# A change to a kernel

A Trainium2 kernel in raw Bass. Each change is traced through the code before it is run; then its result is given, and at the end why.

## The inputs

From the reference program:

~~~python
kernel_name = 'mk_flamingo_gated_d1_seqx_r8_808dc8'
~~~

The reference program's inputs, by name, type and shape:

~~~text
x: float32 [2, 512, 128]
ctx_1024: float32 [2, 32, 128]
g_xattn: float32 [1]
g_ffn: float32 [1]
L0_xattn_Wq: float32 [128, 128]
L0_xattn_bq: float32 [128]
L0_xattn_Wk: float32 [128, 128]
L0_xattn_bk: float32 [128]
L0_xattn_Wv: float32 [128, 128]
L0_xattn_bv: float32 [128]
L0_xattn_Wo: float32 [128, 128]
L0_ffn_Wg: float32 [8, 128]
L0_ffn_W1: float32 [8, 128, 512]
L0_ffn_b1: float32 [8, 512]
L0_ffn_W2: float32 [8, 512, 128]
L0_ffn_b2: float32 [8, 128]
~~~

## The kernel

This version passes the check below. Parts that the changes do not touch are left out, as marked.

~~~python
from contextlib import ExitStack
import concourse.bass as bass
from concourse import mybir
ALU = mybir.AluOpType
ACT = mybir.ActivationFunctionType
AX = mybir.AxisListType
F32 = mybir.dt.float32
F16 = mybir.dt.float16
BF16 = mybir.dt.bfloat16
LN_EPS = 1e-5
K_SCALE = 16.0
P_LOG_SCALE = 5.545177444479562
# ... lines 13 to 16 left out
W_SCALE = 256.0
H_SCALE = 16.0
MASKED = -3.0e38
def gated_block(nc, x, ctx_in, g_xattn, g_ffn, Wq, bq, Wk, bk, Wv, bv, Wo, Wg, W1, b1, W2, b2, out):
    B, N, D = x.shape
    M = ctx_in.shape[1]
    H = 16
    HD = D // H
    E, _, I = W1.shape
    P = 128
    T = N // P
    G = H * M // P
    HG = H // G
    C = I // P
    VC = HG * HD + HG
    BIAS_ROWS = 33
    MAX_ROWS = 32 + H
    GATE_ROWS = 32 + E
    assert (B, N, D, M, E, I) == (2, 512, 128, 32, 8, 512)
    R_WG, R_B1, R_BQ, R_BK = 0, E, E + E * C, E + E * C + 1
    R_ALL = R_BK + 1
    S = B * E
    with ExitStack() as stack:
        def sb(name, shape, dt):
            return stack.enter_context(nc.sbuf_tensor(name, shape, dt))
        def sem(name):
            return stack.enter_context(nc.semaphore(name))
        bank = [stack.enter_context(nc.psum_tensor(f"bank{i}", [P, 512], F32)) for i in range(8)]
        ones = sb("ones", [P, P], F32)
        ident = sb("ident", [P, P], F32)
        ident_b = sb("ident_b", [P, P], BF16)
        ones33 = sb("ones33", [BIAS_ROWS, P], F16)
        head_mask = sb("head_mask", [P, H], F32)
# ... lines 50 to 56 stand in the diff
        wkvo = sb("wkvo", [P, 3, D], F32)
        wq_sb = sb("wq_sb", [P, D], F32)
        smalls = sb("smalls", [R_ALL, D], F32)
        bv_row = sb("bv_row", [1, D], F32)
        g_row = sb("g_row", [1, 2], F32)
        b2_sb = sb("b2_sb", [GATE_ROWS, D], F32)
        wT = sb("wT", [P, 3, D], F32)
        ctxT = sb("ctxT", [P, B * M], F32)
        ctxT4 = sb("ctxT4", [P, B, HG, M], F32)
        smallT = sb("smallT", [P, R_ALL], F32)
        bq33 = sb("bq33", [P, BIAS_ROWS], F32)
        tanh_g = sb("tanh_g", [P, 2], F32)
        half_gate = sb("half_gate", [P, 2], F32)
        b2_hi = sb("b2_hi", [GATE_ROWS, D], F16)
        b2_lo = sb("b2_lo", [GATE_ROWS, D], F16)
        wo32 = sb("wo32", [P, D], F32)
        wo_hi = sb("wo_hi", [P, D], F16)
        wo_lo = sb("wo_lo", [P, D], F16)
        kT = sb("kT", [P, B, M], F32)
        k_bd = sb("k_bd", [P, B, H, M], F32)
        kq_hi = sb("kq_hi", [P, B, H * M], F16)
        kq_lo = sb("kq_lo", [P, B, H * M], F16)
        bias33 = sb("bias33", [BIAS_ROWS, B, H * M], F16)
        bias_col = sb("bias_col", [P, B, G], F32)
        v32 = sb("v32", [P, B, D], F32)
        vr = sb("vr", [P, B, G, VC], F16)
        v_lo = sb("v_lo", [P, B, G, HG * HD], F16)
# ... lines 84 to 89 left out
        x_hi = sb("x_hi", [P, B, N], F16)
        x_lo = sb("x_lo", [P, B, N], F16)
        maxes = sb("maxes", [P, B, T, H], F32)
        max_hl = sb("max_hl", [P, B, T, MAX_ROWS], BF16)
        maxT = sb("maxT", [MAX_ROWS, B, N], BF16)
        p32 = sb("p32", [P, B, G, N], F32)
        p_hi = sb("p_hi", [P, B, G, N], F16)
        p_lo = sb("p_lo", [P, B, G, N], F16)
        r_den = sb("r_den", [P, B, T, G, HG], F32)
        o32 = xln
        o_hi = sb("o_hi", [P, B, N], F16)
        o_lo = sb("o_lo", [P, B, N], F16)
        x1 = sb("x1", [P, B, T, D], F32)
        zln = xln
        zT = k_bd[:, :, :, :].rearrange("p b h m -> p b (h m)")
        z_hi = sb("z_hi", [P, B, N], F16)
        z_lo = sb("z_lo", [P, B, N], F16)
# ... lines 107 to 119 left out
        gates_hl = sb("gates_hl", [P, B, T, GATE_ROWS], F16)
        gatesT = sb("gatesT", [GATE_ROWS, B, N], F16)
        w_scale = sb("w_scale", [P, I], F32)
        unit = sb("unit", [P, I], F32)
        raw1 = sb("raw1", [P, E, I], F32)
        raw2 = sb("raw2", [P, E, C * D], F32)
        w1_hi = sb("w1_hi", [P, E * I], F16)
# ... lines 127 to 133 stand in the diff
        gated = sb("gated", [P, 2, N], F32)
        accT = sb("accT", [P, B, N], F32)
        out_sb = xln
        ld_x = [sem(f"ld_x{b}") for b in range(B)]
# ... lines 138 to 142 left out
        consts, pool_step, w_step = (sem(n) for n in ("consts", "pool_step", "w_step"))
        wkT_ps, wT_ps, smallT_ps, kT_ps, v_ps, g_ps = (
            sem(n) for n in ("wkT_ps", "wT_ps", "smallT_ps", "kT_ps", "v_ps", "g_ps"))
        ident_done, head_mask_done, bq33_zero, wkT_done, ctxT4_done = (
            sem(n) for n in ("ident_done", "head_mask_done", "bq33_zero", "wkT_done", "ctxT4_done"))
        wT_done, ctxT_done, smallT_done, bq33_done, tanh_done = (
            sem(n) for n in ("wT_done", "ctxT_done", "smallT_done", "bq33_done", "tanh_done"))
        kT_done, kbd_done, kq_ps, bias_row_ps, bias_col_ps = (
            sem(n) for n in ("kT_done", "kbd_done", "kq_ps", "bias_row_ps", "bias_col_ps"))
        kq_hi_done, kq_lo_done, bias_row_done, bias_col_done, v_done, wo_done = (
            sem(n) for n in ("kq_hi_done", "kq_lo_done", "bias_row_done", "bias_col_done", "v_done", "wo_done"))
        dve_step = sem("dve_step")
        xln_done, xT_ps, x_hi_done, x_lo_done = (sem(n) for n in ("xln_done", "xT_ps", "x_hi_done", "x_lo_done"))
        var_done, rstd_done = sem("var_done"), sem("rstd_done")
        scores_ps, max_done, max_split, maxT_ps, maxT_done = (
            sem(n) for n in ("scores_ps", "max_done", "max_split", "maxT_ps", "maxT_done"))
# ... lines 159 to 162 left out
        zln_done, zT_ps, zT_done, z_hi_done, z_lo_done = (
            sem(n) for n in ("zln_done", "zT_ps", "zT_done", "z_hi_done", "z_lo_done"))
# ... lines 165 to 167 left out
        b2_done, b2_ps, acc_begun, gate_ps, gate_done = (
            sem(n) for n in ("b2_done", "b2_ps", "acc_begun", "gate_ps", "gate_done"))
        w1_split, w2_split = sem("w1_split"), sem("w2_split")
        up_ps, gelu_done, hi_dve, hi_act, h_split, down_ps, gated_done, acc_done = (
            sem(n) for n in ("up_ps", "gelu_done", "hi_dve", "hi_act", "h_split", "down_ps", "gated_done", "acc_done"))
# ... lines 173 to 176 left out
        w2_dram = W2.rearrange("e (c p) d -> p e c d", p=P)
        wT_bank = bank[3][:, 0:D].rearrange("p (w d) -> p w d", w=1)
        wvoT_bank = bank[5][:, 0:2 * D].rearrange("p (w d) -> p w d", w=2)
        ctxT_bank = bank[1][:, 0:B * M]
# ... lines 181 to 189 stand in the diff
        scoresT_bank = [bank[4], bank[5]]
        maxT_bank = [bank[7], bank[6]]
# ... lines 192 to 202 stand in the diff
        block = stack.enter_context(nc.Block())
        def part(start, size):
            return slice(start, start + size) if isinstance(start, int) else bass.ds(start, size)
        @block.sync
        def _(sp):
# ... lines 208 to 212 left out
            for e in range(E):
                sp.dma_start(raw1[:, e, :], W1[e]).then_inc(ld_w[e], 16)
# ... lines 215 to 224 left out
        def _(pool):
            gp = nc.gpsimd
            gp.memset(ones[:, :], 1.0).then_inc(pool_step, 1)
            pool.wait_ge(pool_step, 1)
            gp.affine_select(out=ident[:, :], in_=ones[:, :], pattern=[[-1, P]], compare_op=ALU.is_equal, fill=0.0,
                             base=0, channel_multiplier=1).then_inc(ident_done, 1)
            gp.memset(bq33[:, :], 0.0).then_inc(bq33_zero, 1)
            gp.memset(head_mask[:, :], K_SCALE * HD ** -0.5).then_inc(pool_step, 1)
            gp.memset(neg_half[:, :], -0.5).then_inc(pool_step, 1)
            pool.wait_ge(pool_step, 3)
            gp.affine_select(out=head_mask[:, :], in_=head_mask[:, :], pattern=[[-HD, H]], compare_op=ALU.is_ge,
                             fill=0.0, base=0, channel_multiplier=1).then_inc(pool_step, 1)
            pool.wait_ge(pool_step, 4)
            gp.affine_select(out=head_mask[:, :], in_=head_mask[:, :], pattern=[[HD, H]], compare_op=ALU.is_ge,
                             fill=0.0, base=HD - 1, channel_multiplier=-1).then_inc(head_mask_done, 1)
            def rstd_of(n):
                pool.wait_ge(var_done, n + 1)
                gp.tensor_tensor(rstd[:, n % B, :], var_eps[:, n % B, :], neg_half[:, :],
                                 ALU.pow).then_inc(rstd_done, 1)
# ... lines 244 to 264 stand in the diff
            gp.affine_select(out=ident_b[:, :], in_=ones[:, :], pattern=[[-1, P]], compare_op=ALU.is_equal, fill=0.0,
                             base=0, channel_multiplier=1).then_inc(consts, 1)
            gp.affine_select(out=ident_h[:, :], in_=ones[:, :], pattern=[[-1, P]], compare_op=ALU.is_equal, fill=0.0,
                             base=0, channel_multiplier=1).then_inc(consts, 1)
            gp.memset(gates_hl[:, :, :, :], 0.0).then_inc(consts, 1)
            gp.memset(b2_hi[:, :], 0.0).then_inc(consts, 1)
            gp.memset(b2_lo[:, :], 0.0).then_inc(consts, 1)
            gp.iota(expert_no[:, :, :], [[0, T], [1, E]], base=0, channel_multiplier=0,
                    allow_small_or_imprecise_dtypes=True).then_inc(consts, 1)
            gp.memset(w_scale[:, :], W_SCALE).then_inc(pool_step, 1)
            gp.memset(unit[:, :], 1.0).then_inc(pool_step, 1)
            pool.wait_ge(pool_step, 12)
            def split_weights(e):
                pool.wait_ge(ld_w[e], 32)
                for n, (raw, hi, lo, done) in enumerate(((raw1, w1_hi, w1_lo, w1_split),
# ... lines 280 to 296 stand in the diff
                    s = E + 2 * pair + k
                    pool.wait_ge(acc_done, s)
                    pool.wait_ge(gated_done, s + 1)
                    gp.tensor_tensor(accT[:, 1, :], accT[:, 1, :], gated[:, k, :], ALU.add).then_inc(acc_done, 1)
        @block.scalar
        def _(act):
            ac = nc.scalar
# ... lines 304 to 312 left out
            def high_half(dst, src, ready, value, done):
                act.wait_ge(ready, value)
                ac.copy(dst, src).then_inc(done, 1)
            def x_high(b):
# ... lines 317 to 322 stand in the diff
            def exponentials(b, g):
                act.wait_ge(scoresT_ps, b * G + g + 1)
                ac.activation(p32[:, b, g, :], scoresT_bank[g % 2][:, :], ACT.Exp, bias=bias_col[:, b, g:g + 1],
                              scale=1.0 / K_SCALE).then_inc(exp_done, 1)
            def p_high(b, g):
                act.wait_ge(exp_done, b * G + g + 1)
                ac.copy(p_hi[:, b, g, :], p32[:, b, g, :]).then_inc(p_hi_done, 1)
            def o_high(b):
                high_half(o_hi[:, b, :], oT_bank[b][:, :], oT_ps, b + 1, o_hi_done)
            def z_high(b):
                high_half(z_hi[:, b, :], zT_bank[b][:, :], zT_ps, b + 1, z_hi_done)
                act.wait_ge(z_lo_done, b + 1)
                ac.copy(zT[:, b, :], zT_bank[b][:, :]).then_inc(zT_done, 1)
            def router_tanh(b):
                act.wait_ge(gap_done, b + 1)
                ac.activation(th[:, b, :], gap[:, b, :], ACT.Tanh, scale=0.5).then_inc(th_done, 1)
# ... lines 339 to 351 stand in the diff
                for c in range(C):
                    act.wait_ge(up_ps, C * s + c + 1)
                    act.wait_ge(smallT_done, 1)
                    ac.activation(h32[k][:, c, :], up_bank[c][:, :], ACT.Gelu, bias=smallT[:, part(R_B1 + e * C + c, 1)],
                                  scale=1.0 / W_SCALE).then_inc(gelu_done, 1)
                if not isinstance(s, int) or s >= 2:
                    act.wait_ge(down_ps, s - 1)
                act.wait_ge(gelu_done, C * s + C)
                ac.activation(h_hi[:, k, 2:4, :], h32[k][:, 2:4, :], ACT.Copy, scale=H_SCALE).then_inc(hi_act, 1)
            act.wait_ge(wkT_ps, 1)
            ac.copy(wT[:, 0, :], wT_bank[:, 0, :]).then_inc(wkT_done, 1)
            act.wait_ge(kT_ps, 1)
            act.wait_ge(smallT_done, 1)
            ac.activation(kT[:, :, :], kT_bank.rearrange("p (b m) -> p b m", b=B), ACT.Identity,
                          bias=smallT[:, R_BK:R_BK + 1]).then_inc(kT_done, 1)
            x_high(0)
            kq_high(0)
            act.wait_ge(wT_ps, 1)
# ... lines 370 to 416 stand in the diff
            def product(out_, a_hi, a_lo, b_hi, b_lo, start=True, stop=True):
                te.matmul(out_, a_hi, b_hi, start=start, stop=False, skip_group_check=True)
                te.matmul(out_, a_hi, b_lo, start=False, stop=False, skip_group_check=True)
                return te.matmul(out_, a_lo, b_hi, start=False, stop=stop, skip_group_check=True)
            def transpose_x(b):
                pe.wait_ge(xln_done, b + 1)
                for t in range(T):
                    t_ = te.transpose(xT_bank[b][:, t * P:(t + 1) * P], xln[:, b, t, :], ident[:, :])
                t_.then_inc(xT_ps, 1)
            def keys(b):
                pe.wait_ge(kbd_done, b + 1)
                te.matmul(kq_bank[b][:, :], wq_sb[:, :], k_bd[:, b].rearrange("p h m -> p (h m)"), start=True,
                          stop=True).then_inc(kq_ps, 1)
                te.matmul(bias_row_bank[b][0:BIAS_ROWS, :], bq33[:, :], k_bd[:, b].rearrange("p h m -> p (h m)"),
                          start=True, stop=True).then_inc(bias_row_ps, 1)
            def scores(b, *tiles):
                for t in tiles:
                    if t == 0:
                        pe.wait_ge(x_hi_done, b + 1)
                        pe.wait_ge(x_lo_done, b + 1)
                        pe.wait_ge(kq_hi_done, b + 1)
                        pe.wait_ge(kq_lo_done, b + 1)
                        pe.wait_ge(bias_row_done, b + 1)
                    n = b * T + t
                    if n >= 2:
                        pe.wait_ge(max_done, n - 1)
                    rows = slice(t * P, (t + 1) * P)
                    product(scores_bank[n % 2][:, :], x_hi[:, b, rows], x_lo[:, b, rows], kq_hi[:, b, :],
# ... lines 445 to 450 stand in the diff
                    t_ = te.transpose(maxT_bank[b][0:MAX_ROWS, t * P // 2:(t + 1) * P // 2].bitcast(BF16),
                                      max_hl[:, b, t, :], ident_b[:, :])
                t_.then_inc(maxT_ps, 1)
            def scores_transposed(b, *groups):
                for g in groups:
                    n = b * G + g
                    if g == 0:
                        pe.wait_ge(maxT_done, b + 1)
                    if n >= 2:
                        pe.wait_ge(exp_done, n - 1)
                    rows = slice(g * P, (g + 1) * P)
                    product(scoresT_bank[n % 2][:, :], kq_hi[:, b, rows], kq_lo[:, b, rows], x_hi[:, b, :],
                            x_lo[:, b, :], stop=False)
                    te.matmul(scoresT_bank[n % 2][:, :], neg_sel[:, g].rearrange("p h m -> p (h m)"), maxT[:, b, :],
                              start=False, stop=True, skip_group_check=True).then_inc(scoresT_ps, 1)
            def values(b):
                pe.wait_ge(p_hi_done, (b + 1) * G)
                pe.wait_ge(p_lo_done, (b + 1) * G)
                for half in range(2):
                    for u in range(2):
                        t = 2 * half + u
                        rows = slice(t * P, (t + 1) * P)
                        for g in range(G):
                            at = (u * G + g) * VC
                            first = u == 0 and g == 0
                            last = u == 1 and g == G - 1
                            full = pv_bank[half][:, at:at + VC]
                            te.matmul(full, p_hi[:, b, g, rows], vr[:, b, g, :], start=first, stop=False,
                                      skip_group_check=True)
                            te.matmul(full[:, 0:HG * HD], p_hi[:, b, g, rows], v_lo[:, b, g, :], start=False,
                                      stop=False, skip_group_check=True)
                            t_ = te.matmul(full, p_lo[:, b, g, rows], vr[:, b, g, :], start=False, stop=last,
                                           skip_group_check=True)
                    t_.then_inc(pv_ps, 1)
            def transpose_o(b):
                for t in range(T):
                    if t % 2 == 0:
                        pe.wait_ge(o_done, 2 * b + t // 2 + 1)
                    t_ = te.transpose(oT_bank[b][:, t * P:(t + 1) * P], o32[:, b, t, :], ident[:, :])
                t_.then_inc(oT_ps, 1)
            def attention_out(b):
                pe.wait_ge(o_hi_done, b + 1)
                pe.wait_ge(o_lo_done, b + 1)
                for t in range(T):
                    rows = slice(t * P, (t + 1) * P)
                    t_ = product(attn_bank[b][:, rows], o_hi[:, b, rows], o_lo[:, b, rows], wo_hi[:, :], wo_lo[:, :],
                                 start=(t == 0), stop=(t == T - 1))
                t_.then_inc(attn_ps, 1)
            def transpose_z(b):
                pe.wait_ge(zln_done, b + 1)
                for t in range(T):
                    t_ = te.transpose(zT_bank[b][:, t * P:(t + 1) * P], zln[:, b, t, :], ident[:, :])
                t_.then_inc(zT_ps, 1)
            def router(b):
                pe.wait_ge(zT_done, b + 1)
                for t in range(T):
                    t_ = te.matmul(logits_bank[b][:, t * E:(t + 1) * E], zT[:, b, t * P:(t + 1) * P],
                                   smallT[:, R_WG:R_WG + E], start=True, stop=True)
                t_.then_inc(logits_ps, 1)
            def transpose_gates(b):
                pe.wait_ge(gates_done, b + 1)
                pe.wait_ge(z_lo_done, b + 1)
                for t in range(T):
# ... lines 514 to 530 stand in the diff
                        pe.wait_ge(gelu_done, C * s - C + c + 1)
                    cols = part(e * I + c * P, P)
                    product(up_bank[c][:, :], w1_hi[:, cols], w1_lo[:, cols], z_hi[:, b, :],
                            z_lo[:, b, :]).then_inc(up_ps, 1)
            def down(s, e, k):
                if not isinstance(s, int) or s >= 2:
                    pe.wait_ge(gated_done, s - 1)
                for c in range(C):
                    if c % 2 == 0:
                        pe.wait_ge(h_split, 2 * s + c // 2 + 1)
                    cols = part(e * C * D + c * D, D)
                    t_ = product(down_bank[k][:, :], w2_hi[:, cols], w2_lo[:, cols], h_hi[:, k, c, :], h_lo[:, k, c, :],
                                 start=(c == 0), stop=(c == C - 1))
                t_.then_inc(down_ps, 1)
            def up0(e):
                pe.wait_ge(w1_split, e + 1)
                up(e, 0, e)
            def down0(e):
                pe.wait_ge(w2_split, e + 1)
# ... lines 550 to 556 stand in the diff
            pe.wait_ge(ident_done, 1)
            pe.wait_ge(ld_wk, 16)
            te.transpose(wT_bank[:, 0, :], wkvo[:, 0, :], ident[:, :]).then_inc(wkT_ps, 1)
            pe.wait_ge(ld_ctx, 16)
            te.transpose(ctxT_bank, ctx_sb[:, :], ident[0:B * M, 0:B * M])
            pe.wait_ge(ld_small, 64)
            te.transpose(smallT_bank, smalls[:, :], ident[0:R_ALL, 0:R_ALL]).then_inc(smallT_ps, 1)
            pe.wait_ge(wkT_done, 1)
            pe.wait_ge(ctxT_done, 1)
            te.matmul(kT_bank, wT[:, 0, :], ctxT[:, :], start=True, stop=True).then_inc(kT_ps, 1)
# ... lines 567 to 569 left out
            keys(0)
            pe.wait_ge(ld_wvo, 32)
            for w in range(1, 3):
                t_ = te.transpose(wvoT_bank[:, w - 1, :], wkvo[:, w, :], ident[:, :])
            t_.then_inc(wT_ps, 1)
            pe.wait_ge(ld_rows, 48)
            pe.wait_ge(wT_done, 1)
            te.matmul(g_bank, ones[0:1, :], g_row[:, :], start=True, stop=True).then_inc(g_ps, 1)
# ... lines 578 to 605 stand in the diff
            scores(1, 2)
            transpose_o(0)
# ... lines 608 to 663 stand in the diff
        def _(dve):
            ve = nc.vector
            count = [0]
# ... lines 667 to 678 left out
            def normalise(dst, src, b, value, done):
                dve.wait_ge(rstd_done, value)
                for t in range(T):
                    i_ = ve.tensor_scalar(dst[:, b, t, :], src[:, b, t, :], moments[:, b, t, 0:1],
                                          rstd[:, b, t:t + 1], ALU.subtract, ALU.mult)
                i_.then_inc(done, 1)
            def apart(b):
                ve.tensor_tensor(k_bd[:, b], kT[:, b, :].unsqueeze(1).to_broadcast([P, H, M]),
                                 head_mask[:, :].unsqueeze(2).to_broadcast([P, H, M]), ALU.mult).then_inc(kbd_done, 1)
# ... lines 688 to 690 left out
            def x_low(b):
                low_half(x_lo[:, b, :], xT_bank[b][:, :], x_hi[:, b, :], x_hi_done, b + 1).then_inc(x_lo_done, 1)
            def keys_low(b):
                low_half(kq_lo[:, b, :], kq_bank[b][:, :], kq_hi[:, b, :], kq_hi_done, b + 1).then_inc(kq_lo_done, 1)
                dve.wait_ge(bias_row_ps, b + 1)
                link(ve.tensor_copy(bias33[:, b, :], bias_row_bank[b][0:BIAS_ROWS, :]))
                ve.tensor_tensor(bias33[32:33, b, :], bias_row_bank[b][32:33, :], bias33[32:33, b, :],
                                 ALU.subtract).then_inc(bias_row_done, 1)
            def maxima(b, *tiles):
                for t in tiles:
                    n = b * T + t
                    dve.wait_ge(scores_ps, n + 1)
                    ve.tensor_reduce(maxes[:, b, t, :], scores_bank[n % 2][:, :].rearrange("p (h m) -> p h m", h=H),
                                     AX.X, ALU.max).then_inc(max_done, 1)
            def split_maxima(b):
                dve.wait_ge(max_done, T * (b + 1))
# ... lines 707 to 709 left out
            def values():
                dve.wait_ge(v_ps, 1)
                for b in range(B):
                    link(ve.tensor_tensor(
                        v32[:, b, :].rearrange("p (g h d) -> p (g h) d", g=G, h=HG),
                        v_bank[:, b, :].rearrange("p (g h d) -> p (g h) d", g=G, h=HG),
                        group_mask[:, :, :].rearrange("p g h -> p (g h)").unsqueeze(2).to_broadcast([P, H, HD]),
                        ALU.mult))
                    v_ = v32[:, b, :].rearrange("p (g c) -> p g c", g=G)
                    ve.tensor_scalar(vr[:, b, :, HG * HD:VC], group_mask[:, :, :], 1.0 / O_SCALE, None, ALU.mult)
                    link(ve.tensor_copy(vr[:, b, :, 0:HG * HD], v_))
                    i_ = ve.tensor_tensor(v_lo[:, b, :, :], v_, vr[:, b, :, 0:HG * HD], ALU.subtract)
                i_.then_inc(v_done, 1)
            def output_weights():
                dve.wait_ge(tanh_done, 1)
                dve.wait_ge(wT_done, 1)
# ... lines 726 to 741 left out
            def p_low(b, g):
                dve.wait_ge(p_hi_done, b * G + g + 1)
                ve.tensor_tensor(p_lo[:, b, g, :], p32[:, b, g, :], p_hi[:, b, g, :],
                                 ALU.subtract).then_inc(p_lo_done, 1)
            def normalise_heads(b, half):
# ... lines 747 to 750 left out
                ve.tensor_tensor(
                    o32[:, b, 2 * half:2 * half + 2, :].rearrange("p t (g h d) -> p (t g) h d", g=G, h=HG),
                    sums[:, :, 0:HG * HD].rearrange("p u (h d) -> p u h d", h=HG),
                    r_.unsqueeze(3).to_broadcast([P, 2 * G, HG, HD]), ALU.mult).then_inc(o_done, 1)
            def o_low(b):
                low_half(o_lo[:, b, :], oT_bank[b][:, :], o_hi[:, b, :], o_hi_done, b + 1).then_inc(o_lo_done, 1)
            def residual(b):
                dve.wait_ge(attn_ps, b + 1)
                link(ve.scalar_tensor_tensor(
                    out=x1[:, b].rearrange("p t d -> p (t d)"), in0=attn_bank[b][:, :],
                    scalar=1.0 / (O_SCALE * WO_SCALE), in1=x_sb[:, b].rearrange("p t d -> p (t d)"), op0=ALU.mult,
                    op1=ALU.add))
                moments_of(x1, b)
            def z_low(b):
                low_half(z_lo[:, b, :], zT_bank[b][:, :], z_hi[:, b, :], z_hi_done, b + 1).then_inc(z_lo_done, 1)
            def wide(ap):
                return ap.unsqueeze(2).to_broadcast([P, T, E])
            def first_of(b, values_, top, pick):
                link(ve.tensor_reduce(top[:, b, :], values_, AX.X, ALU.max))
                link(ve.tensor_tensor(r_a[:, b], values_, wide(top[:, b, :]), ALU.is_equal))
                link(ve.scalar_tensor_tensor(out=r_b[:, b], in0=r_a[:, b], scalar=-float(E), in1=expert_no[:, :, :],
                                             op0=ALU.mult, op1=ALU.add))
                link(ve.tensor_reduce(least[:, b, :], r_b[:, b], AX.X, ALU.min))
                link(ve.tensor_tensor(pick[:, b], r_b[:, b], wide(least[:, b, :]), ALU.is_equal))
            def choose(b):
# ... lines 776 to 780 left out
                link(ve.scalar_tensor_tensor(out=logits[:, b], in0=pick1[:, b], scalar=MASKED, in1=logits[:, b],
                                             op0=ALU.mult, op1=ALU.add))
                first_of(b, logits[:, b], top2, pick2)
                ve.tensor_tensor(gap[:, b, :], top1[:, b, :], top2[:, b, :], ALU.subtract).then_inc(gap_done, 1)
            def weigh(b):
                dve.wait_ge(th_done, b + 1)
                ve.tensor_scalar(w_1[:, b, :], th[:, b, :], 1.0, half_gate[:, 0:1], ALU.add, ALU.mult)
                link(ve.tensor_scalar(w_2[:, b, :], th[:, b, :], -1.0, half_gate[:, 1:2], ALU.add, ALU.mult))
                ve.tensor_tensor(pick1[:, b], pick1[:, b], wide(w_1[:, b, :]), ALU.mult)
                link(ve.tensor_tensor(pick2[:, b], pick2[:, b], wide(w_2[:, b, :]), ALU.mult))
# ... lines 791 to 794 left out
            def split_hidden(s, k):
                if not isinstance(s, int) or s >= 2:
                    dve.wait_ge(down_ps, s - 1)
                for j in range(2):
                    chunks = slice(2 * j, 2 * j + 2)
                    if j == 0:
                        dve.wait_ge(gelu_done, C * s + 2)
                        ve.tensor_scalar(h_hi[:, k, chunks, :], h32[k][:, chunks, :], H_SCALE, None,
                                         ALU.mult).then_inc(hi_dve, 1)
                        dve.wait_ge(hi_dve, s + 1)
                    else:
                        dve.wait_ge(hi_act, s + 1)
                    ve.scalar_tensor_tensor(out=h_lo[:, k, chunks, :], in0=h32[k][:, chunks, :], scalar=H_SCALE,
# ... lines 808 to 820 stand in the diff
                dve.wait_ge(acc_begun, 1)
                if e >= 1:
                    dve.wait_ge(acc_done, e)
                dve.wait_ge(gated_done, e + 1)
                ve.tensor_tensor(accT[:, 0, :], accT[:, 0, :], gated[:, e % 2, :], ALU.add).then_inc(acc_done, 1)
# ... lines 826 to 837 left out
            ve.tensor_copy(bq33[:, 0:1], smallT[:, R_BQ:R_BQ + 1])
            ve.tensor_copy(bq33[:, 32:33], smallT[:, R_BQ:R_BQ + 1]).then_inc(bq33_done, 1)
# ... lines 840 to 842 left out
            for b in range(B):
                for h in range(HG):
                    i_ = ve.tensor_copy(ctxT4[:, b, h, :], ctxT_bank[:, b * M:(b + 1) * M])
            i_.then_inc(ctxT4_done, 1)
            x_low(0)
            dve.wait_ge(ld_x[1], 16)
            moments_of(x_sb, 1)
            keys_low(0)
            apart(1)
# ... lines 852 to 862 stand in the diff
            normalise_heads(0, 1)
            output_weights()
            maxima(1, 2)
            o_low(0)
            maxima(1, 3)
            split_maxima(1)
            residual(0)
# ... lines 870 to 901 stand in the diff
            with dve.Fori(0, E // 2 - 1) as pair:
                for k in range(2):
                    s, e = E + 2 * pair + k, 2 * pair + k
                    split_hidden(s + 1, 1 - k)
                    gate(s, 1, e, k)
            split_hidden(S - 1, 1)
            gate(S - 2, 1, E - 2, 0)
            finish(0)
            gate(S - 1, 1, E - 1, 1)
# ... lines 911 to 927 left out
~~~

## The check

Each version is built for the chip and then run in the instruction-level simulator with its race detector on. The run must end, and the outputs must be finite and agree with the reference within bounds. A version can fail by a data race, a semaphore race, a deadlock, NaN or inf, wrong values, a read of memory that it has not written, or a refusal by the build. The simulator fills memory that was never written with NaN and refuses most reads of bytes that still belong to an earlier tile.

## Change 1, to the kernel above

~~~diff
--- before.py
+++ after.py
@@ -50,7 +50,7 @@
         group_mask = sb("group_mask", [P, G, HG], F32)
         neg_sel = sb("neg_sel", [MAX_ROWS, G, HG, M], BF16)
         expert_no = sb("expert_no", [P, T, E], F32)
-        pick_expert = sb("pick_expert", [GATE_ROWS, E, P], F16)
+        pick_expert = sb("pick_expert", [GATE_ROWS, E * P], F16)
         ident_h = sb("ident_h", [P, P], F16)
         x_sb = sb("x_sb", [P, B, T, D], F32)
         ctx_sb = sb("ctx_sb", [B * M, D], F32)
@@ -127,7 +127,8 @@
         w1_lo = sb("w1_lo", [P, E * I], F16)
         w2_hi = sb("w2_hi", [P, E * C * D], F16)
         w2_lo = sb("w2_lo", [P, E * C * D], F16)
-        gate_all = [sb("gate_all", [P, E, N], F32), raw1]
+        gate_all = sb("gate_all", [P, E, N], F32)
+        gate_now = gate_all
         h32 = [p32[:, 0], sb("h32", [P, C, N], F32)]
         h_hi = sb("h_hi", [P, 2, C, N], F16)
         h_lo = sb("h_lo", [P, 2, C, N], F16)
@@ -181,9 +182,9 @@
         smallT_bank = bank[1][:, B * M:B * M + R_ALL]
         kT_bank = bank[2][:, 0:B * M]
         g_bank = bank[5][:, 256:258]
-        bias_col_bank = bank[7][:, 0:B * G]
+        bias_col_bank = [bank[5], bank[6]]
         v_bank = bank[0][:, 0:B * D].rearrange("p (b d) -> p b d", b=B)
-        kq_bank = [bank[4], bank[5]]
+        kq_bank = [bank[4], bank[3]]
         bias_row_bank = [bank[6], bank[6]]
         xT_bank = [bank[0], bank[1]]
         scores_bank = [bank[2], bank[3]]
@@ -192,11 +193,11 @@
         pv_bank = [bank[0], bank[1]]
         oT_bank = [bank[6], bank[0]]
         attn_bank = [bank[7], bank[1]]
-        zT_bank = [bank[6], bank[0]]
+        zT_bank = [bank[0], bank[0]]
         logits_bank = [bank[0], bank[1]]
         gatesT_bank = [bank[1], bank[0]]
         b2_bank = [bank[0], bank[1]]
-        gate_bank = [[bank[1], bank[0]], [bank[0], bank[1]]]
+        gate_bank = [bank[1], bank[0]]
         up_bank = [bank[4], bank[5], bank[6], bank[7]]
         down_bank = [bank[2], bank[3]]
         out_bank = [bank[0], bank[1]]
@@ -244,21 +245,21 @@
             rstd_of(0)
             gp.memset(group_mask[:, :, :], 1.0).then_inc(pool_step, 1)
             gp.memset(neg_sel[:, :, :, :], 0.0).then_inc(pool_step, 1)
-            gp.memset(pick_expert[:, :, :], 0.0).then_inc(pool_step, 1)
+            gp.memset(pick_expert[:, :], 0.0).then_inc(pool_step, 1)
             gp.memset(ones33[:, :], 1.0).then_inc(consts, 1)
             pool.wait_ge(pool_step, 7)
             gp.affine_select(out=group_mask[:, :, :], in_=group_mask[:, :, :], pattern=[[0, G], [-M, HG]],
                              compare_op=ALU.is_ge, fill=0.0, base=0, channel_multiplier=1).then_inc(pool_step, 1)
             gp.affine_select(out=neg_sel[:, :, :, :], in_=neg_sel[:, :, :, :], pattern=[[-HG, G], [-1, HG], [0, M]],
                              compare_op=ALU.not_equal, fill=-1.0, base=0, channel_multiplier=1).then_inc(pool_step, 1)
-            gp.affine_select(out=pick_expert[:, :, :], in_=pick_expert[:, :, :], pattern=[[-1, E], [0, P]],
+            gp.affine_select(out=pick_expert[:, :], in_=pick_expert[:, :], pattern=[[-1, E], [0, P]],
                              compare_op=ALU.not_equal, fill=1.0, base=0, channel_multiplier=1).then_inc(pool_step, 1)
             pool.wait_ge(pool_step, 10)
             gp.affine_select(out=group_mask[:, :, :], in_=group_mask[:, :, :], pattern=[[0, G], [M, HG]],
                              compare_op=ALU.is_ge, fill=0.0, base=M - 1, channel_multiplier=-1).then_inc(consts, 1)
             gp.affine_select(out=neg_sel[:, :, :, :], in_=neg_sel[:, :, :, :], pattern=[[-HG, G], [-1, HG], [0, M]],
                              compare_op=ALU.not_equal, fill=-1.0, base=-32, channel_multiplier=1).then_inc(consts, 1)
-            gp.affine_select(out=pick_expert[:, :, :], in_=pick_expert[:, :, :], pattern=[[-1, E], [0, P]],
+            gp.affine_select(out=pick_expert[:, :], in_=pick_expert[:, :], pattern=[[-1, E], [0, P]],
                              compare_op=ALU.not_equal, fill=1.0, base=-32, channel_multiplier=1).then_inc(consts, 1)
             gp.memset(max_hl[:, :, :, :], 0.0).then_inc(consts, 1)
             rstd_of(1)
@@ -280,17 +281,16 @@
                                                          (raw2, w2_hi, w2_lo, w2_split))):
                     gp.tensor_tensor(raw[:, e, :], raw[:, e, :], w_scale[:, :], ALU.mult).then_inc(w_step, 1)
                     pool.wait_ge(w_step, 4 * e + 2 * n + 1)
-                    gp.tensor_copy(hi[:, e * I:(e + 1) * I], raw[:, e, :]).then_inc(w_step, 1)
+                    gp.tensor_tensor(hi[:, e * I:(e + 1) * I], raw[:, e, :], unit[:, :], ALU.mult).then_inc(w_step, 1)
                     pool.wait_ge(w_step, 4 * e + 2 * n + 2)
                     gp.tensor_tensor(lo[:, e * I:(e + 1) * I], raw[:, e, :], hi[:, e * I:(e + 1) * I],
                                      ALU.subtract).then_inc(done, 1)
-            for e in range(4):
+            for e in range(3):
                 split_weights(e)
             rstd_of(2)
-            for e in range(4, 7):
+            for e in range(3, E):
                 split_weights(e)
             rstd_of(3)
-            split_weights(7)
             pool.wait_ge(acc_begun, B)
             with pool.Fori(0, E // 2) as pair:
                 for k in range(2):
@@ -317,6 +317,10 @@
                 high_half(x_hi[:, b, :], xT_bank[b][:, :], xT_ps, b + 1, x_hi_done)
             def kq_high(b):
                 high_half(kq_hi[:, b, :], kq_bank[b][:, :], kq_ps, b + 1, kq_hi_done)
+            def bias_columns(b):
+                act.wait_ge(bias_col_ps, b + 1)
+                ac.activation(bias_col[:, b, :], bias_col_bank[b][:, 0:G], ACT.Copy, bias=P_LOG_SCALE,
+                              scale=1.0 / K_SCALE).then_inc(bias_col_done, 1)
             def max_rows(b):
                 act.wait_ge(maxT_ps, b + 1)
                 ac.copy(maxT[:, b, :], maxT_bank[b][0:MAX_ROWS, 0:N // 2].bitcast(BF16)).then_inc(maxT_done, 1)
@@ -339,13 +343,18 @@
             def gate_rows(b):
                 act.wait_ge(gatesT_ps, b + 1)
                 ac.copy(gatesT[:, b, :], gatesT_bank[b][0:GATE_ROWS, 0:N // 2].bitcast(F16)).then_inc(gatesT_done, 1)
+            def begin_acc(b):
                 act.wait_ge(b2_ps, b + 1)
                 ac.activation(accT[:, b, :], b2_bank[b][:, :], ACT.Copy,
                               scale=1.0 / (GATE_SCALE * B2_SCALE)).then_inc(acc_begun, 1)
-            def spread_gates(b, *experts):
+            def keep_gates(*experts):
                 for e in experts:
-                    act.wait_ge(gate_ps, b * E + e + 1)
-                    ac.copy(gate_all[b][:, e, :], gate_bank[b][e % 2][:, :]).then_inc(gate_done, 1)
+                    act.wait_ge(gate_ps, e + 1)
+                    ac.copy(gate_all[:, e, :], gate_bank[e % 2][:, :]).then_inc(gate_done, 1)
+            def keep_gates1(s, k):
+                act.wait_ge(gated_done, s - 1)
+                act.wait_ge(gate_ps, s + 1)
+                ac.copy(gate_now[:, k, :], gate_bank[0][:, :]).then_inc(gate_done, 1)
             def gelus(s, e, k):
                 if not isinstance(s, int) or s >= 2:
                     act.wait_ge(h_split, 2 * s - 2)
@@ -370,47 +379,47 @@
             ac.copy(wT[:, 1:3, :], wvoT_bank).then_inc(wT_done, 1)
             act.wait_ge(g_ps, 1)
             ac.activation(tanh_g[:, :], g_bank, ACT.Tanh).then_inc(tanh_done, 1)
-            act.wait_ge(bias_col_ps, 1)
-            ac.activation(bias_col[:, :, :], bias_col_bank.rearrange("p (b g) -> p b g", b=B), ACT.Copy,
-                          bias=P_LOG_SCALE, scale=1.0 / K_SCALE).then_inc(bias_col_done, 1)
             x_high(1)
-            kq_high(1)
+            bias_columns(0)
             max_rows(0)
             act.wait_ge(bias_col_done, 1)
             for g in range(G):
                 exponentials(0, g)
                 p_high(0, g)
+                if g == 1:
+                    kq_high(1)
             o_high(0)
+            bias_columns(1)
             max_rows(1)
+            act.wait_ge(bias_col_done, 2)
             for g in range(G):
                 exponentials(1, g)
             z_high(0)
             gelus(0, 0, 0)
             router_tanh(0)
             gelus(1, 1, 1)
+            gelus(2, 2, 0)
             gate_rows(0)
-            spread_gates(0, 0, 1)
+            begin_acc(0)
+            keep_gates(0, 1)
             for g in range(G):
                 p_high(1, g)
-            spread_gates(0, 2, 3)
-            gelus(2, 2, 0)
-            spread_gates(0, 4, 5, 6, 7)
+            keep_gates(2, 3)
             gelus(3, 3, 1)
+            keep_gates(4, 5, 6, 7)
+            gelus(4, 4, 0)
             o_high(1)
-            gelus(4, 4, 0)
+            gelus(5, 5, 1)
+            gelus(6, 6, 0)
             z_high(1)
-            gelus(5, 5, 1)
             router_tanh(1)
+            gelus(7, 7, 1)
             gate_rows(1)
-            act.wait_ge(w1_split, E)
-            spread_gates(1, 0, 1)
-            gelus(6, 6, 0)
-            spread_gates(1, 2, 3)
-            gelus(7, 7, 1)
-            spread_gates(1, 4, 5, 6, 7)
+            begin_acc(1)
             with act.Fori(0, E // 2) as pair:
                 for k in range(2):
                     gelus(E + 2 * pair + k, 2 * pair + k, k)
+                    keep_gates1(E + 2 * pair + k, k)
         @block.tensor
         def _(pe):
             te = nc.tensor
@@ -445,6 +454,12 @@
                             kq_lo[:, b, :], stop=False)
                     te.matmul(scores_bank[n % 2][:, :], ones33[:, :], bias33[:, b, :], start=False, stop=True,
                               skip_group_check=True).then_inc(scores_ps, 1)
+            def bias_columns(b):
+                pe.wait_ge(bias_row_done, b + 1)
+                for g in range(G):
+                    t_ = te.matmul(bias_col_bank[b][:, g:g + 1], bias33[:, b, g * P:(g + 1) * P], ones33[:, 0:1],
+                                   start=True, stop=True)
+                t_.then_inc(bias_col_ps, 1)
             def transpose_max(b):
                 pe.wait_ge(max_split, b + 1)
                 for t in range(T):
@@ -514,17 +529,22 @@
                     t_ = te.transpose(gatesT_bank[b][0:GATE_ROWS, t * P // 2:(t + 1) * P // 2].bitcast(F16),
                                       gates_hl[:, b, t, :], ident_h[:, :])
                 t_.then_inc(gatesT_ps, 1)
+            def b2_sum(b):
                 pe.wait_ge(gatesT_done, b + 1)
                 te.matmul(b2_bank[b][:, :], b2_hi[:, :], gatesT[:, b, :], start=True, stop=False)
                 te.matmul(b2_bank[b][:, :], b2_lo[:, :], gatesT[:, b, :], start=False, stop=True).then_inc(b2_ps, 1)
-            def spread_gates(b, *experts):
+            def spread_gates0(*experts):
                 for e in experts:
                     if e == 1:
-                        pe.wait_ge(acc_begun, b + 1)
+                        pe.wait_ge(acc_begun, 1)
                     elif e > 1:
-                        pe.wait_ge(gate_done, b * E + e - 1)
-                    te.matmul(gate_bank[b][e % 2][:, :], pick_expert[:, e, :], gatesT[:, b, :], start=True,
+                        pe.wait_ge(gate_done, e - 1)
+                    te.matmul(gate_bank[e % 2][:, :], pick_expert[:, e * P:(e + 1) * P], gatesT[:, 0, :], start=True,
                               stop=True).then_inc(gate_ps, 1)
+            def spread_gates1(s, e):
+                pe.wait_ge(gate_done, s)
+                te.matmul(gate_bank[0][:, :], pick_expert[:, part(e * P, P)], gatesT[:, 1, :], start=True,
+                          stop=True).then_inc(gate_ps, 1)
             def up(s, b, e):
                 for c in range(C):
                     if not isinstance(s, int) or s >= 1:
@@ -550,7 +570,6 @@
                 down(e, e, e % 2)
             def transpose_out(b):
                 pe.wait_ge(acc_done, (b + 1) * E)
-                pe.wait_ge(gate_done, B * E)
                 for t in range(T):
                     t_ = te.transpose(out_bank[b][:, t * P:(t + 1) * P], accT[:, b, t * P:(t + 1) * P], ident[:, :])
                 t_.then_inc(out_ps, 1)
@@ -578,28 +597,20 @@
             pe.wait_ge(consts, 11)
             pe.wait_ge(kT_done, 1)
             scores(0, 0, 1, 2, 3)
-            pe.wait_ge(tanh_done, 1)
-            pe.wait_ge(kbd_done, 2)
-            for b in range(B):
-                for g in range(G):
-                    t_ = te.matmul(bias_col_bank[:, b * G + g:b * G + g + 1],
-                                   k_bd[:, b, g * HG:(g + 1) * HG].rearrange("p h m -> p (h m)"), bq33[:, 0:1],
-                                   start=True, stop=True)
-            t_.then_inc(bias_col_ps, 1)
-            transpose_x(1)
-            pe.wait_ge(bias_row_done, 1)
-            pe.wait_ge(wT_done, 1)
-            keys(1)
-            pe.wait_ge(bias_col_done, 1)
-            transpose_max(0)
-            pe.wait_ge(x_lo_done, 1)
+            pe.wait_ge(ctxT4_done, 1)
             for b in range(B):
                 te.matmul(v_bank[:, b, :], ctxT4[:, b].rearrange("p h m -> p (h m)"), wT[:, 1, :], start=True,
                           stop=False)
                 t_ = te.matmul(v_bank[:, b, :], ones[0:1, :], bv_row[:, :], start=False, stop=True)
             t_.then_inc(v_ps, 1)
-            pe.wait_ge(kq_lo_done, 2)
-            scores_transposed(0, 0, 1, 2, 3)
+            transpose_x(1)
+            pe.wait_ge(tanh_done, 1)
+            bias_columns(0)
+            transpose_max(0)
+            scores_transposed(0, 0, 1)
+            pe.wait_ge(max_done, T)
+            keys(1)
+            scores_transposed(0, 2, 3)
             scores(1, 0, 1)
             pe.wait_ge(v_done, 1)
             values(0)
@@ -608,56 +619,60 @@
             scores(1, 3)
             pe.wait_ge(wo_done, 1)
             attention_out(0)
+            bias_columns(1)
+            pe.wait_ge(bias_col_done, 2)
             transpose_max(1)
             scores_transposed(1, 0, 1, 2, 3)
             transpose_z(0)
-            router(0)
             pe.wait_ge(z_hi_done, 1)
             pe.wait_ge(z_lo_done, 1)
             pe.wait_ge(exp_done, B * G)
             up0(0)
+            router(0)
             up0(1)
+            down0(0)
+            up0(2)
             transpose_gates(0)
-            spread_gates(0, 0, 1)
-            down0(0)
-            spread_gates(0, 2, 3)
-            up0(2)
-            spread_gates(0, 4, 5)
             down0(1)
-            spread_gates(0, 6, 7)
+            b2_sum(0)
+            spread_gates0(0, 1)
             up0(3)
+            spread_gates0(2, 3)
+            down0(2)
+            spread_gates0(4, 5)
+            up0(4)
+            spread_gates0(6, 7)
             pe.wait_ge(gate_done, E)
             values(1)
-            down0(2)
+            down0(3)
             transpose_o(1)
-            up0(4)
+            up0(5)
             attention_out(1)
-            down0(3)
+            down0(4)
+            up0(6)
             transpose_z(1)
+            down0(5)
             router(1)
-            up0(5)
-            down0(4)
+            up0(7)
             transpose_gates(1)
-            spread_gates(1, 0, 1)
-            up0(6)
-            down0(5)
-            spread_gates(1, 2, 3)
-            up0(7)
-            spread_gates(1, 4, 5)
             down0(6)
-            spread_gates(1, 6, 7)
+            b2_sum(1)
             pe.wait_ge(z_hi_done, 2)
             pe.wait_ge(z_lo_done, 2)
             up(E, 1, 0)
             down0(7)
+            pe.wait_ge(acc_begun, B)
             with pe.Fori(0, E // 2 - 1) as pair:
                 for k in range(2):
                     s, e = E + 2 * pair + k, 2 * pair + k
                     up(s + 1, 1, e + 1)
+                    spread_gates1(s, e)
                     down(s, e, k)
             up(S - 1, 1, E - 1)
+            spread_gates1(S - 2, E - 2)
             down(S - 2, E - 2, 0)
             transpose_out(0)
+            spread_gates1(S - 1, E - 1)
             down(S - 1, E - 1, 1)
             transpose_out(1)
         @block.vector
@@ -808,13 +823,13 @@
                                             in1=h_hi[:, k, chunks, :], op0=ALU.mult,
                                             op1=ALU.subtract).then_inc(h_split, 1)
             def gate(s, b, e, k):
-                dve.wait_ge(gate_done, b * E + E if b else s + 1)
+                dve.wait_ge(gate_done, s + 1)
                 if not isinstance(s, int) or s >= 2:
                     dve.wait_ge(acc_done, s - 1)
                 dve.wait_ge(down_ps, s + 1)
                 ve.scalar_tensor_tensor(
                     out=gated[:, k, :], in0=down_bank[k][:, :], scalar=1.0 / (H_SCALE * W_SCALE * GATE_SCALE),
-                    in1=gate_all[b][:, part(e, 1), :].rearrange("p e n -> p (e n)"), op0=ALU.mult,
+                    in1=gate_now[:, k, :] if b else gate_all[:, e, :], op0=ALU.mult,
                     op1=ALU.mult).then_inc(gated_done, 1)
             def accumulate0(e):
                 gate(e, 0, e, e % 2)
@@ -852,11 +867,12 @@
             normalise(xln, x_sb, 1, 2, xln_done)
             maxima(0, 0, 1, 2, 3)
             split_maxima(0)
+            values()
             x_low(1)
-            keys_low(1)
-            values()
             for g in range(G):
                 p_low(0, g)
+                if g == 1:
+                    keys_low(1)
             maxima(1, 0)
             normalise_heads(0, 0)
             maxima(1, 1)
@@ -870,32 +886,32 @@
             normalise(zln, x1, 0, B + 1, zln_done)
             router_constants()
             z_low(0)
+            split_hidden(0, 0)
             choose(0)
-            split_hidden(0, 0)
+            split_hidden(1, 1)
             weigh(0)
-            split_hidden(1, 1)
+            split_hidden(2, 0)
             accumulate0(0)
             for g in range(G):
                 p_low(1, g)
-            split_hidden(2, 0)
             accumulate0(1)
             split_hidden(3, 1)
+            accumulate0(2)
+            split_hidden(4, 0)
             normalise_heads(1, 0)
             normalise_heads(1, 1)
-            accumulate0(2)
+            accumulate0(3)
             o_low(1)
-            split_hidden(4, 0)
+            split_hidden(5, 1)
             residual(1)
-            accumulate0(3)
+            accumulate0(4)
             normalise(zln, x1, 1, B + 2, zln_done)
+            split_hidden(6, 0)
             z_low(1)
+            accumulate0(5)
             choose(1)
-            split_hidden(5, 1)
-            accumulate0(4)
+            split_hidden(7, 1)
             weigh(1)
-            split_hidden(6, 0)
-            accumulate0(5)
-            split_hidden(7, 1)
             accumulate0(6)
             split_hidden(E, 0)
             accumulate0(7)
~~~

### Trace

1. Hunks in order.
   - `pick_expert` becomes `[40, 1024]` F16, same bytes.
   - `gate_all` loses its `raw1` half; `gate_now` names the same buffer.
   - `bias_col_bank` becomes banks 5 and 6, `kq_bank[1]` bank 3, `zT_bank` bank 0 twice, `gate_bank` one pair (1, 0).
   - Pool: flat memset and `affine_select` on `pick_expert`; the `hi` copy becomes a multiply by `unit`; `rstd_of(2)` and `rstd_of(3)` move.
   - ACT: `bias_columns`, `begin_acc`, `keep_gates`, `keep_gates1`, new order, no `w1_split` wait.
   - PE: `bias_columns` from `bias33`, `b2_sum`, `spread_gates0`, `spread_gates1`, new order, `transpose_out` loses its `gate_done` wait.
   - DVE: `gate` waits `s + 1` and reads `gate_now`; new order.

2. Pool. `unit` is `[P, 512]`, and both raw rows hold 512 elements. It is memset before `pool.wait_ge(pool_step, 12)`. `w_step` still gains two per pass. Does `rstd_of(3)` after expert 7 block anyone? `split_weights` waits only on `ld_w`, so Pool reaches it without PE. `rstd_of(2)` waits for `residual(0)`, whose chain needs no expert weight. The flat `affine_select` has pattern counts 8 × 128 = 1024, the size of its operand, in the same address order. The values are right; whether a builder insists on equal rank is not shown, and that stays a small risk.

3. Bias columns. `bq33` has bias in columns 0 and 32 and zeros elsewhere, so `bias33` holds the f16 value in row 0 and the remainder in row 32. Multiplying by `ones33[:, 0:1]` over 33 rows gives their sum, the old column value. Both operands are F16, and `consts >= 11` precedes them on PE. Bank 5 held `wvoT` and `g_bank`; `wait_ge(wT_done, 1)` and `wait_ge(tanh_done, 1)` close those reads.

4. Can `scores_transposed(0, 0, 1)` overwrite bank 5 while ACT reads the columns? It waits `maxT_done >= 1`, posted by `max_rows(0)` after `bias_columns(0)` on ACT. The Trainium skill's PSUM page calls the ScalarE queue strict FIFO. Moreover ACT must finish its activation in order for the later copy's completion increment to mean anything; DVE's `ctxT4` loop, with one increment on its last copy, uses the same kind of ordering. The margin is small but the order exists. For batch 1, bank 6 is reused at once by `transpose_max(1)`, and `pe.wait_ge(bias_col_done, 2)` is explicit.

5. `keys(1)` in bank 3. Earlier user: `scores_bank[1]`, tiles 1 and 3. `pe.wait_ge(max_done, T)` gives 4, so both are read. Bank 6 `bias_row` of batch 0 was read before `bias_row_done` 1. Later `scores(1, 0, 1)` tile 1 writes bank 3 after `kq_hi_done` 2 and `kq_lo_done` 2. For deadlock: ACT runs `kq_high(1)` after `exponentials(0, 1)`, which needs `scoresT_ps` 2, issued before `keys(1)`. DVE runs `keys_low(1)` after `p_low(0, 1)`. Both proceed.

6. Values and x. `v_bank` in bank 0 follows the batch 0 x reads (`x_hi_done`, `x_lo_done` in `scores(0, ...)`). `transpose_x(1)` in bank 1 follows `ctxT4_done`, and `kT_done` covers `smallT`. `group_mask` is ordered for DVE through `scores_ps`, which PE posts after `consts` 11.

7. Bank 6 and 0, middle. `transpose_o(0)` writes bank 6 after `bias_row_done` 2. `bias_columns(1)` follows `o_hi_done` and `o_lo_done`. `transpose_z(0)` writes bank 0; its last reader was `normalise_heads(0, 0)`, closed by `o_done`. `router(0)` writes bank 0 after `zT_done` 1, which ACT posts after `z_lo_done`, closing both reads. `up(0)` into banks 4 to 7 follows `exp_done` 8, `maxT_done` 2 and `zln_done`, which covers `residual(0)`.

8. Gates for batch 0. `transpose_gates(0)` uses bank 1, `b2_sum(0)` bank 0 after `gates_done` covered the logits read. `spread_gates0`: e=0 bank 1 after `gatesT_done`; e=1 bank 0 after `acc_begun` 1; e=4 waits `gate_done` 3, e=7 waits 6. Is there a cycle? ACT order is gelus 0, tanh, gelus 1, gelus 2, `gate_rows(0)`. gelus 2 needs `down_ps` 1 and `up_ps` 12; PE issues `down0(0)` and `up0(2)` before `transpose_gates(0)`. `down0(2)` needs `gated_done` 1, from `accumulate0(0)`, which needs `down_ps` 1, `gate_done` 1, both earlier. ACT then does gates 2, 3, gelus 3, gates 4 to 7; `up0(4)` needs gelus 3 only, and `spread_gates0(6, 7)` needs gate reads 5 and 6. Then `gate_done` 8 frees banks 0 and 1 for `values(1)`.

9. Second half before the loops. `down0(3)` needs `gated_done` 2 and `h_split` 8; DVE has both before its heads. `down0(4)` needs split 5, placed before `residual(1)`. `transpose_z(1)` in bank 0 follows `o_hi_done` and `o_lo_done` 2. DVE reaches `zln` after `accumulate0(4)`, for which PE has issued `down0(4)`. ACT gelus 6 need `up0(6)`, issued before `transpose_z(1)`. `choose(1)` follows `accumulate0(5)`, whose `down0(5)` precedes `router(1)`. `up0(7)` precedes `transpose_gates(1)`; gelus 7 and `split_hidden(7, 1)` precede `weigh(1)`. `b2_sum(1)` uses bank 1 after the logits read; `gatesT_bank[1]` uses bank 0 after `zT_done` 2. `down0(7)` waits `gated_done` 6 from `accumulate0(5)`. No cycle.

10. Loop, s=8. `up(9)` needs gelus 8; `spread_gates1(8, 0)` waits `gate_done` 8 and has `acc_begun` 2, so bank 1 is free. ACT waits `gated_done` 7 and `gate_ps` 9, writes slot 0, `gate_done` 9. DVE `gate(8)` waits 9. Slot 0 was last read by `gate(0)`. At s=10, ACT waits `gated_done` 9, so `gate(8)` has read slot 0. At s=9, is slot 1 free? Its reader was `gate(1)`, and the wait is 8. `gate(8)` needs `keep_gates1(8)`, which needs only `gate(6)`; no circular wait. s=15: `gate_done` 15, `gated_done` 14, slot 1 read by `gate(13)`.

11. Ends. `transpose_out(0)` in bank 0: the last reader there is `gate_rows(1)`, closed by `gatesT_done` 2. `transpose_out(1)` in bank 1 waits `acc_done` 16, which descends from `gated_done` 16 and `gate_done` 16. `spread_gates1(15)` follows `transpose_out(0)`; `acc_done` 8 does not depend on it. `raw1` now has no second user, so dropping `act.wait_ge(w1_split, E)` leaves nothing open. Each moved semaphore keeps one incrementing engine, except `acc_done`, whose hand-over at 8 is unchanged.

12. Weighing. No fault was reached. The riskiest new access is the ACT write of `gate_now[:, k, :]` over a slot in use, closed by `act.wait_ge(gated_done, s - 1)`; next is the bank 5 reuse closed by `maxT_done`. The remaining doubt is the builder's view of the flat `affine_select`. The forecast is a pass.

Verdict before the run: it passes the check (chance of passing: 86 in 100).

### Result

The version passed the check.

## Why change 1 passed

A near version failed with a data race:

~~~text
PsumBankConflict: PSUM bank conflict (core 0): PE WRITE(bank6) and the earlier Activation READ(bank6) both use PSUM bank 6, partitions 0-31, and nothing orders them: the earlier instruction is Activation instruction #36 and engine PE is only synchronized with Activation instructions through #35.
Prior Instruction I-307 : ACT TensorCopy wait:S[z_lo_done]>=1 out=[dt.float32@k_bd_set:[[1024, 128], [1, 512]]] in=[dt.float32@bank6_set:[[512, 128], [1, 512]]]  update:S[zT_done]++1
[cut]
~~~

From that version to this one:

~~~diff
--- before.py
+++ after.py
@@ -194,5 +194,5 @@
         oT_bank = [bank[6], bank[0]]
         attn_bank = [bank[7], bank[1]]
-        zT_bank = [bank[6], bank[0]]
+        zT_bank = [bank[0], bank[0]]
         logits_bank = [bank[0], bank[1]]
         gatesT_bank = [bank[1], bank[0]]
~~~

The easiest place to break was PSUM bank 6 under the new order, in which `up0(0)` runs before `router(0)`. `z_high(0)` reads `zT_bank[0]` on ACT twice; the second read is `ac.copy(zT[:, b, :], zT_bank[b][:, :]).then_inc(zT_done, 1)`, issued after `z_lo_done`. Before `up0(0)`, PE waits for `z_hi_done`, `z_lo_done` and `exp_done`, but not `zT_done`, and `up_bank[2]` is `bank[6]`.

The near version had `zT_bank = [bank[6], bank[0]]`. Its message names a PE write to bank 6 and the earlier ACT copy that waits `z_lo_done` and updates `zT_done`, with nothing ordering them. The PE instruction is not named; it is likely the chunk 2 matmul of `up0(0)`.

This version's `zT_bank = [bank[0], bank[0]]` moves that read off banks 4 to 7. The next PE write to bank 0 is `router(0)`, behind `pe.wait_ge(zT_done, b + 1)`. Before the change, `router(0)` stood ahead of `up0(0)`, so the same wait protected bank 6.

The rule comes from the message: a write and a read of one bank and one partition quadrant by two engines need an order. The Trainium skill's PSUM page likewise asks for semaphores by bank and quadrant.

On a chip. No chip run of this version is shown, and a pass in the simulator leaves that open.

The trace in hindsight. Step 7 decided it: `router(0)` writes bank 0 after `zT_done` 1, and the earlier users of banks 4 to 7 are closed. Step 12 ranked the `gate_now` slots as riskiest instead of this reordering.

False words:
- Step 2, "`split_weights` waits only on `ld_w`, so Pool reaches it without PE": it also waits for Pool's own `w_step`, and `rstd_of(2)` stands before experts 3 to 7 and waits for `var_done` 3, which descends from PE's `attention_out(0)`.
- Step 8, "`up0(4)` needs gelus 3 only": it also waits for `w1_split` 5.
- Step 9, "`down0(4)` needs split 5": it waits for `h_split` 9 and 10, posted by `split_hidden(4, 0)`, and for `gated_done` 3.
- Step 10, "which needs only `gate(6)`": `keep_gates1(8)` also waits for `gate_ps` 9.

None of these makes a cycle. The result settles the doubt over the flat `affine_select`: the build accepts it and the values agree. Steps 2 and 12 left that open as a matter of unseen builder behaviour.

To carry over. When matmuls are moved ahead of a call that held a semaphore wait, list every bank they write and check that each bank's last read on another engine, including a second read of the same bank, is covered by a wait that still comes first.
